# Second-norm arithmetic split between VectorE and GpSimd, and the tail of phase 2 overlapped with the start of phase 3

A Trainium2 kernel in raw Bass, reviewed for correctness before it was run.

## The reference

~~~python
import numpy as np
import jax
import jax.numpy as jnp
def _softmax(x, axis=-1):
    return jax.nn.softmax(x, axis=axis)
def _gelu(x):
    return jax.nn.gelu(x, approximate=True)
def _silu(x):
    return jax.nn.silu(x)
def _sigmoid(x):
    return jax.nn.sigmoid(x)
def _layernorm(x, axis=-1, eps=1e-05):
    m = jnp.mean(x, axis=axis, keepdims=True)
    v = jnp.var(x, axis=axis, keepdims=True)
    return (x - m) / jnp.sqrt(v + eps)
def _scatter_add(tgt, idx, src, axis=0):
    return tgt.at[idx].add(src)
def _segment_sum(src, seg, n):
    return jax.ops.segment_sum(src, seg, n)
kernel_name = 'mk_adj_resnorm_d2_adj_r2_af69b3'
def setup_inputs(seed: int=0):
    np.random.seed(seed)
    _w = jnp.asarray
    def _rec_inputs():
        import jax
        import jax.numpy as jnp
        _gk = jax.random.key(seed)
        x = -0.000929 + 1 * jax.random.normal(jax.random.fold_in(_gk, 1), (8, 2048, 64), jnp.float32)
        _a = jax.random.bernoulli(jax.random.fold_in(_gk, 2), 0.000976562, (8, 2048, 2048))
        _a = jnp.logical_or(_a, jnp.eye(2048, dtype=bool))
        _af = _a.astype(jnp.float32)
        _af = _af * jax.random.uniform(jax.random.fold_in(_gk, 3), (8, 2048, 2048), jnp.float32, 0.05, 1)
        adj = _af
        return (x, adj)
    x, adj = _rec_inputs()
    def _L0_gnn_setup():
        import jax, jax.numpy as jnp
        import numpy as np
        B, N, C, R = (4, 2048, 64, 16)
        EPS = 1e-12
        key = jax.random.key(seed)
        k_x, k_w, k_u = jax.random.split(key, 3)
        x = jax.random.normal(k_x, (B, N, C), dtype=jnp.float32)
        W = jax.random.uniform(k_w, (B, N, N), dtype=jnp.float32)
        U = 0.01 * jax.random.normal(k_u, (N, R), dtype=jnp.float32)
        w_scale = jnp.asarray(1.0, dtype=jnp.float32)
        return {'x': x, 'W': W, 'U': U, 'w_scale': w_scale}
    _L0_gnn_all = _L0_gnn_setup()
    _L0_gnn_in = {k: v for k, v in _L0_gnn_all.items() if k in ('U', 'w_scale')}
    del _L0_gnn_all
    def _L1_gnn_setup():
        import jax, jax.numpy as jnp
        import numpy as np
        key = jax.random.key(seed)
        k1, k2 = jax.random.split(key)
        B, N, D = (16, 1024, 64)
        nodes = jax.random.normal(k1, (B, N, D), dtype=jnp.float32)
        edges = jax.random.uniform(k2, (B, N, N), dtype=jnp.float32)
        return {'nodes': nodes, 'edges': edges}
    _L1_gnn_all = _L1_gnn_setup()
    _L1_gnn_in = {k: v for k, v in _L1_gnn_all.items() if k in ()}
    del _L1_gnn_all
    return {'x': x, 'adj': adj, 'L0_gnn_U': _L0_gnn_in['U'], 'L0_gnn_w_scale': _L0_gnn_in['w_scale']}
def reference(x, adj, L0_gnn_U, L0_gnn_w_scale):
    import jax
    import jax.numpy as jnp
    def _L0_gnn_ref(x, W, U, w_scale):
        import jax, jax.numpy as jnp
        import numpy as np
        B, N, C, R = (4, 2048, 64, 16)
        EPS = 1e-12
        Ws = 0.5 * (W + jnp.swapaxes(W, -1, -2))
        A = jax.nn.sigmoid(U @ U.T)
        K = Ws * A[None, :, :]
        deg = jnp.maximum(K.sum(axis=-1), EPS)
        d = jax.lax.rsqrt(deg)
        K = K * d[:, :, None] * d[:, None, :]
        return w_scale * jnp.einsum('bnm,bmc->bnc', K, x)
    def _L1_gnn_ref(nodes, edges):
        import jax, jax.numpy as jnp
        import numpy as np
        N = nodes.shape[1]
        A = edges + jnp.eye(N, dtype=edges.dtype)
        num = jnp.einsum('bij,bjd->bid', A, nodes)
        denom = jnp.sum(A, axis=2, keepdims=True)
        out = num / denom
        return jnp.where(jnp.isnan(out), jnp.zeros_like(out), out)
    x = _layernorm(x + _L0_gnn_ref(x, adj, L0_gnn_U, L0_gnn_w_scale), axis=-1)
    x = _layernorm(x + _L1_gnn_ref(x, adj), axis=-1)
    return x
_drawn_inputs = setup_inputs
def setup_inputs(seed=0):
    import zlib
    import numpy as np
    out = dict(_drawn_inputs(seed))
    spreads = {}
    factors = {'L0_gnn_U': 64.0}
    for name, (base, spread) in spreads.items():
        noise = np.random.default_rng([zlib.crc32(name.encode()), seed]).standard_normal(out[name].shape)
        drawn = base * np.exp(spread * noise) if base else spread * noise
        out[name] = jnp.asarray(drawn.astype(out[name].dtype))
    for name, factor in factors.items():
        out[name] = (out[name] * factor).astype(out[name].dtype)
    return out
~~~

## The kernel before

This version passed the check below.

Parts that the change does not touch are left out, as marked.

~~~python
from contextlib import ExitStack
import concourse.bass as bass
from concourse import mybir
ALU = mybir.AluOpType
ACT = mybir.ActivationFunctionType
F32 = mybir.dt.float32
BF16 = mybir.dt.bfloat16
AX = mybir.AxisListType
P = 128
B, N, C = 8, 2048, 64
R = 16
NB = N // P
G = 4
NG = NB // G
SW = G * P
EPS_DEG = 1e-12
EPS_LN = 1e-5
TERMS = 8
H, M, L = 0, 1, 2
STAT_PARTS = (H, M, H, M, L, H, L, M)
MOVE_PARTS = (H, H, M, M, H, L, M, L)
STRIPS = [(j, i, r) for j in range(NG) for i in range(j + 1) for r in range(G)]
NS = len(STRIPS)
STRIP_NO = {s: n for n, s in enumerate(STRIPS)}
SUMS_AFTER = {}
# ... lines 26 to 35 left out
SUM_ORDER = (2, 0, 1, 3)
COL_PARTS = [(_j, _h, G // 2) for _j in SUM_ORDER[:-1] for _h in (0, G // 2)] + [(NG - 1, 0, G)]
PART_AFTER = {STRIP_NO[(NG - 1, 0, 0)] + 1 + _n: _n for _n in range(len(COL_PARTS) - 1)}
KEEP_AFTER = {STRIP_NO[(NG - 1, 0, 0)] + 2 * _n + 4: _g for _n, _g in enumerate(SUM_ORDER[:-1])}
DEGREES_AT = {max([STRIP_NO[(NG - 1, _g, G - 1)] + 2] + [_s + 1 for _s in KEEP_AFTER if KEEP_AFTER[_s] == _g]): _g
              for _g in range(NG - 1)}
ROW_SUM_AFTER = {STRIP_NO[(1, 0, 1)] + _n: 2 * G + _n for _n in range(G)}
ROW_SUM_AFTER.update({STRIP_NO[(2, 0, 0)] + _n: 3 * G + _n for _n in range(G)})
LN2_START_AT = STRIP_NO[(2, 0, 0)]
LN2_MEAN_AFTER = STRIP_NO[(2, 1, 0)]
LN2_VAR_AFTER = STRIP_NO[(2, 2, 1)]
SUPERS = [(0, j) for j in (3, 0, 2, 1)] + [(i, j) for i in range(1, NG) for j in reversed(range(i, NG))]
ROW_END = [[s for s in SUPERS if s[0] == i][-1] for i in range(NG)]
EARLY = 2
EARLY_AFTER = {STRIP_NO[(NG - 1, 2, 1)] + _n: _n for _n in range(EARLY * G // 2)}
TURNS = [(i, j, r) for i, j in SUPERS for r in range(G) if not (i == j and r == G - 1)]
NT = len(TURNS)
P1_TURNS = [(i, j, r) for j in range(NG - 1) for i in range(j + 1) for r in range(G) if not (i == j and r == G - 1)]
P2_TURNS = [t for t in TURNS if t[1] == NG - 1]
_first = len([t for t in P1_TURNS if t[1] < NG - 2])
P1_TURN_AFTER = {STRIP_NO[(NG - 2, 0, 2)] + _n: _n for _n in range(_first)}
P1_TURN_AFTER.update({STRIP_NO[(NG - 1, 1, 1)] + _n: _first + _n for _n in range(len(P1_TURNS) - _first)})
TURN_BANK = [1 if t[1] < NG - 2 else 2 for t in P1_TURNS]
UPPER_AFTER = {STRIP_NO[(1, 0, 1)]: [(0, 1)], STRIP_NO[(1, 1, 1)]: [(0, 2)], STRIP_NO[(1, 1, G - 1)]: [(1, 2)]}
UP_STEPS = 3 + (NG - 1) + 2
LAST_TURN = {(i, j): n for n, (i, j, r) in enumerate(TURNS)}
K_AT = {}
_at = 0
for _i, _j in SUPERS:
    for _r in range(G):
        K_AT[(_i, _j, _r)] = _at
        _at += SW if _i != _j else SW - P * _r
K_COLS = _at
LAST_STEPS = 11
LN2_STEPS = 8
def build(nc, x, adj, u, w_scale, out, u_scratch):
    with ExitStack() as ctx:
        def sb(name, shape, dt=F32):
            return ctx.enter_context(nc.sbuf_tensor(name, shape, dt))
        def sem(name):
            return ctx.enter_context(nc.semaphore(name))
        w_sb = sb("w_sb", [P, NB, N])
        k_sb = sb("k_sb", [P, K_COLS])
        z_sb = sb("z_sb", [P, NB, C])
        u_stat = sb("u_stat", [P, N], BF16)
        colsum_sb = sb("colsum_sb", [P, SW])
        u_move = [colsum_sb[:, i * SW // 2:(i + 1) * SW // 2].bitcast(BF16) for i in range(2)]
        ident = sb("ident", [P, P])
        ones = sb("ones", [P, 32])
        pick = sb("pick", [P, 1])
        row_parts = sb("row_parts", [P, NB, NG])
        deg = sb("deg", [P, NB])
        d_sb = sb("d_sb", [P, NB])
        scaled_d = sb("scaled_d", [P, NB])
        w_low = sb("w_low", [P, NB])
        w_up = sb("w_up", [P, NG - 1, NB])
        denom = sb("denom", [P, NB])
        scale_sb = sb("scale_sb", [P, 1])
        minus_half = sb("minus_half", [P, NB])
        mean = sb("mean", [P, 2, G])
        var = sb("var", [P, 2, G])
# ... lines 97 to 99 left out
        acc_all = ctx.enter_context(nc.psum_tensor("acc", [P, NG, SW], F32))
        acc = [acc_all[:, c, :] for c in range(NG)]
        col_acc = [acc[c] for c in (0, 3, 2, 1)]
        ps_w = [ctx.enter_context(nc.psum_tensor(f"ps_w{i}", [P, SW], F32)) for i in range(2)]
        ps_a = [ctx.enter_context(nc.psum_tensor(f"ps_a{i}", [P, SW], F32)) for i in range(2)]
        x_res = k_sb[:, 0:NB * C].rearrange("p (n c) -> p n c", c=C)
        y_res = k_sb[:, NB * C:NB * C + SW]
        t_sb = [k_sb[:, NB * C + SW + i * G * C:NB * C + SW + (i + 1) * G * C].rearrange("p (n c) -> p n c", c=C)
                for i in range(2)]
        at23, at33 = K_AT[(NG - 2, NG - 1, 0)], K_AT[(NG - 1, NG - 1, 0)]
        y_four = [k_sb[:, at23 + i * SW:at23 + (i + 1) * SW] for i in range(NG)]
        sq2 = k_sb[:, at23:at23 + NB * C].rearrange("p (n c) -> p n c", c=C)
        res2 = k_sb[:, at33:at33 + NB * C].rearrange("p (n c) -> p n c", c=C)
        def in_w(row, cols, dt=F32):
            ap = w_sb[:, row, 0:cols]
            return ap if dt == F32 else ap.bitcast(dt)
        u_nat = in_w(12, NB * R).rearrange("p (n r) -> p n r", r=R)
        u_rest = w_sb[:, 12, 512:512 + NB * R].rearrange("p (n r) -> p n r", r=R)
        u_part = [w_sb[:, 12, 1024 + 128 * i:1024 + 128 * (i + 1)].bitcast(BF16).rearrange("p (n r) -> p n r", r=R)
                  for i in range(3)]
        ident_b = w_sb[:, 12, 1536:1600].bitcast(BF16)
        cat_stat = in_w(13, NB * P // 2, BF16).rearrange("p (n g r) -> p n g r", g=TERMS, r=R)
        cat_move = in_w(14, NB * P // 2, BF16).rearrange("p (n g r) -> p n g r", g=TERMS, r=R)
        move_all = in_w(15, N // 2, BF16)
        small_in = sem("small_in")
# ... lines 125 to 129 left out
        u_stored = sem("u_stored")
        w_row = [sem(f"w_row{n}") for n in range(NB)]
        w_col = {(i, j): sem(f"w_col{i}{j}") for j in range(NG) for i in range(j)}
        move_in = [sem(f"move_in{i}") for i in range(2)]
# ... lines 134 to 153 left out
        kt_ready = sem("kt_ready")
        kt_kept = sem("kt_kept")
        up_summed = sem("up_summed")
        wu_ready = sem("wu_ready")
        wu_kept = sem("wu_kept")
        wu1_ready = sem("wu1_ready")
        wu1_kept = sem("wu1_kept")
        scratch_free = sem("scratch_free")
        y_ready = sem("y_ready")
        y_out = [sem(f"y_out{i}") for i in (1, 2)]
        yn_ready = [sem(f"yn_ready{i}") for i in (1, 2)]
        ln_step = [sem(f"ln_step{i}") for i in (1, 2)]
        var_ready = [sem(f"var_ready{i}") for i in (1, 2)]
        rstd_ready = [sem(f"rstd_ready{i}") for i in (1, 2)]
# ... lines 168 to 197 left out
        def pe_p1_strip(pe, b, s):
# ... lines 199 to 202 left out
            if (i, r) == (0, 0):
                pe.wait_ge(low_summed, b * NB + (j + 1) * G)
            if s >= 2:
                pe.wait_ge(wt_kept, b * NS + s - 1)
# ... lines 207 to 217 left out
        def pe_colsum(pe, b3, b, i, j):
            rows = G if i < j else G - 1
            pe.wait_ge(k_ready, b * NS + STRIP_NO[(j, i, rows - 1)] + 1)
            if i == 0:
                if j == 0:
                    pe.wait_ge(acc0_zero, b + 1)
                elif b3 is not None:
                    pe.wait_ge(ln_step[1], b3 * LN2_STEPS + 2)
            for r in range(rows):
                rhs = k_strip(i, j, r) if i < j else k_turned(i, j, r)
# ... lines 228 to 233 left out
        def pe_colturn(pe, b, n):
            j, first, blocks = COL_PARTS[n]
            pe.wait_ge(col_out, b * len(COL_PARTS) + n + 1)
            for q in range(blocks):
                m = pe.matmul(col_acc[j][:, first + q:first + q + 1], colsum_sb[:, q * P:(q + 1) * P], pick[:, :],
                              start=True, stop=True)
            m.then_inc(col_turned, 1)
        def straight(i, j):
            return [(j, r % 2, i * G + r, k_strip(i, j, r), (P * r if i == j else 0)) for r in range(G)]
        def turned(i, j):
            if i != j:
                at = K_AT[(i, j, 0)]
# ... lines 246 to 252 left out
            return found
        def pe_products(pe, products, begun):
            for c, half, m, rhs, at in products:
                width = rhs.shape[-1] * (rhs.shape[1] if len(rhs.shape) == 3 else 1)
                mm = pe.matmul(acc[c][64 * half:64 * half + 64, at:at + width], z_sb[:, m, :], rhs,
                               start=(c, half) not in begun, stop=True, skip_group_check=True,
                               tile_position=(0, 64 * half))
                begun.add((c, half))
            return mm
        def pe_turn(pe, b, t):
            i, j, r = TURNS[t]
            c0, blocks = turned_cols(i, j, r)
            if t >= 2:
                pe.wait_ge(kt_kept, b * NT + t - 1)
            for q in range(blocks):
                m = pe.transpose(ps_a[t % 2][:, q * P:(q + 1) * P], k_turned(i, j, r)[:, q * P:(q + 1) * P], ident[:, :])
            m.then_inc(kt_ready, 1)
            if (i, j, r) in P2_TURNS:
                n = P2_TURNS.index((i, j, r))
                if n >= 2:
                    pe.wait_ge(wu_kept, b * len(P2_TURNS) + n - 1)
                for q in range(blocks):
                    m = pe.transpose(ps_w[n % 2][:, q * P:(q + 1) * P],
                                     w_sb[:, i * G + r, (c0 + q) * P:(c0 + q + 1) * P], ident[:, :])
                m.then_inc(wu_ready, 1)
        def pe_p1_turn(pe, b3, b, n):
            i, j, r = P1_TURNS[n]
            c0, blocks = turned_cols(i, j, r)
            if n == 0 and b3 is not None:
                pe.wait_ge(ln_step[1], b3 * LN2_STEPS + 2)
            if n == _first:
                pe.wait_ge(sums_kept, b * NG + 1)
            if n > 0:
                pe.wait_ge(wu1_kept, b * len(P1_TURNS) + n)
            for q in range(blocks):
                m = pe.transpose(acc[TURN_BANK[n]][:, q * P:(q + 1) * P],
                                 w_sb[:, i * G + r, (c0 + q) * P:(c0 + q + 1) * P], ident[:, :])
            m.then_inc(wu1_ready, 1)
        def pe_yn(pe, b, ln, c):
            pe.wait_ge(y_out[ln], b * NG + c + 1)
            for q in range(G):
                m = pe.transpose(acc[c][:, q * P:(q + 1) * P], (y_four[c] if ln else y_res)[:, q * P:(q + 1) * P],
                                 ident[:, :])
            m.then_inc(yn_ready[ln], 1)
        def pe_early(pe, b, n, begun):
            if n == 0:
                pe.wait_ge(z_ready, b * NG + 1)
                pe.wait_ge(sums_kept, b * NG + 3)
            i, j = SUPERS[n * 2 // G]
            r = n * 2 % G
            m = pe_products(pe, straight(i, j)[r:r + 2], begun)
            if r + 2 == G:
                m.then_inc(used_straight, 1)
        def pe_p2(pe, b, begun):
            pe.wait_ge(wt_kept, b * NS + NS)
            pe.wait_ge(k_ready, b * NS + NS)
            def finish(s):
                i, j = SUPERS[s]
                pe.wait_ge(kt_kept, b * NT + LAST_TURN[(i, j)] + 1)
                m = pe_products(pe, turned(i, j), begun)
                if s == 0:
                    m.then_inc(scratch_free, 1)
                if (i, j) == ROW_END[i]:
                    m.then_inc(y_ready, 1)
            for s, (i, j) in enumerate(SUPERS):
                if s >= EARLY:
                    pe_products(pe, straight(i, j), begun).then_inc(used_straight, 1)
                turns = [t for t in range(NT) if TURNS[t][:2] == (i, j)]
                for t in turns[:2]:
                    pe_turn(pe, b, t)
                    if t == 0:
                        pe_colturn(pe, b, len(COL_PARTS) - 1)
                if s == 1:
                    pe.wait_ge(z_ready, b * NG + NG)
                if s > 0:
                    finish(s - 1)
                for t in turns[2:]:
                    pe_turn(pe, b, t)
                if s > 0 and SUPERS[s - 1] == ROW_END[i - 1]:
                    pe_yn(pe, b, 0, i - 1)
            finish(len(SUPERS) - 1)
            pe_yn(pe, b, 0, NG - 1)
        def p3_products(k):
            pairs = [(m, c) for c in range(k + 1) for m in range(k * G, (k + 1) * G)]
            pairs += [(m, k) for m in range(k * G)]
            return [(c, m % 2, m, w_sb[:, c * G:(c + 1) * G, m * P:(m + 1) * P], 0) for m, c in pairs]
        def pe_last_p3(pe, b):
            pe.wait_ge(wu1_kept, (b + 1) * len(P1_TURNS))
            pe.wait_ge(wu_kept, (b + 1) * len(P2_TURNS))
            for c in range(NG):
                begun = set()
                for k in range(NG):
                    if c == 0:
                        pe.wait_ge(ln_ready[0], b * NG + k + 1)
                    m = pe_products(pe, [(c, m % 2, m, w_sb[:, c * G:(c + 1) * G, m * P:(m + 1) * P], 0)
                                         for m in range(k * G, (k + 1) * G)], begun)
                m.then_inc(freed, 1)
                if c > 0:
                    pe_yn(pe, b, 1, c - 1)
            pe_yn(pe, b, 1, NG - 1)
        def pe_w1(pe, b3, b1, p2_begun):
            begun = set()
            strips = list(range(NS)) if b1 is not None else []
            by_j = [[s for s in strips if STRIPS[s][0] == j] for j in range(NG)]
            if b1 is None:
                pe_last_p3(pe, b3)
                return
            if b3 is not None:
                pe.wait_ge(wu1_kept, (b3 + 1) * len(P1_TURNS))
                pe.wait_ge(wu_kept, (b3 + 1) * len(P2_TURNS))
                for k in range(NG):
                    pe.wait_ge(ln_ready[0], b3 * NG + k + 1)
                    products = p3_products(k)
                    among = by_j[k - 2] if k >= 2 else []
                    share = -(-len(products) // (len(among) + 1))
                    for n in range(len(among) + 1):
                        part = products[n * share:(n + 1) * share]
                        if part:
                            m = pe_products(pe, part, begun)
                            if (n + 1) * share >= len(products):
                                m.then_inc(freed, 1)
                        if n < len(among):
                            pe_p1_strip(pe, b1, among[n])
            if b1 is not None:
                for s in range(0 if b3 is None else STRIP_NO[(2, 0, 0)], NS):
                    pe_p1_strip(pe, b1, s)
                    if s == LN2_START_AT and b3 is not None:
                        for c in range(NG):
                            pe_yn(pe, b3, 1, c)
                    if s >= STRIP_NO[(2, 0, 2)]:
                        for i, j in SUMS_AFTER.get(s, ()):
                            pe_colsum(pe, b3, b1, i, j)
                    if s - 1 in PART_AFTER:
                        pe_colturn(pe, b1, PART_AFTER[s - 1])
                    if s in P1_TURN_AFTER:
                        pe_p1_turn(pe, b3, b1, P1_TURN_AFTER[s])
                    if s in EARLY_AFTER:
                        pe_early(pe, b1, EARLY_AFTER[s], p2_begun)
                pe_colsum(pe, b3, b1, NG - 1, NG - 1)
        def act_setup(act):
            for n in range(2 * NG):
                act.wait_ge(u_turned, n + 1)
# ... lines 395 to 413 left out
        def act_p1_turn(act, b, n):
            i, j, r = P1_TURNS[n]
            c0, blocks = turned_cols(i, j, r)
            if i < j and r == 0:
                act.wait_ge(up_summed, b * UP_STEPS + [(0, 1), (0, 2), (1, 2)].index((i, j)) + 1)
            act.wait_ge(wu1_ready, b * len(P1_TURNS) + n + 1)
            act.activation(w_sb[:, i * G + r, c0 * P:(c0 + blocks) * P], acc[TURN_BANK[n]][:, 0:blocks * P],
                           ACT.Copy).then_inc(wu1_kept, 1)
        def act_p1(act, b3, b):
            for s in range(NS):
# ... lines 424 to 428 left out
                if (i, r) == (0, 0) and j < 2:
                    for n in range(j * G, (j + 1) * G):
                        act_row_sum(act, b, n)
                if b3 is not None and s == LN2_START_AT:
                    for c in range(NG):
                        act_y_out(act, b3, 1, c)
# ... lines 435 to 440 left out
            if NS - 1 in P1_TURN_AFTER:
                act_p1_turn(act, b, P1_TURN_AFTER[NS - 1])
            act_col_out(act, b, len(COL_PARTS) - 1)
        def act_col_out(act, b, n):
            j, first, blocks = COL_PARTS[n]
            if first == 0:
                act.wait_ge(col_ready, b * NG + j + 1)
            if n > 0:
                act.wait_ge(col_turned, b * len(COL_PARTS) + n)
            act.activation(colsum_sb[:, 0:blocks * P], col_acc[j][:, first * P:(first + blocks) * P], ACT.Copy)\
             .then_inc(col_out, 1)
        def act_y_out(act, b, ln, c, last=False):
            if ln == 0:
                act.wait_ge(y_ready, b * NG + c + 1)
            else:
                act.wait_ge(freed, b * NG + (c + 1 if last else NG))
# ... lines 457 to 459 left out
        def act_p2(act, b):
            for t, (i, j, r) in enumerate(TURNS):
                act.wait_ge(used_straight, b * len(SUPERS) + SUPERS.index((i, j)) + 1)
                act.wait_ge(kt_ready, b * NT + t + 1)
                w = turned_cols(i, j, r)[1] * P
                act.activation(k_turned(i, j, r), ps_a[t % 2][:, 0:w], ACT.Copy).then_inc(kt_kept, 1)
                if i > 0 and j == NG - 1 and r == 1:
                    if i == 1:
                        act.wait_ge(scratch_free, b + 1)
                    act_y_out(act, b, 0, i - 1)
            act_y_out(act, b, 0, NG - 1)
# ... lines 471 to 520 left out
        def dve_keep_sums(v, b, g):
            v.wait_ge(col_turned, b * len(COL_PARTS) + min(2 * SUM_ORDER.index(g) + 2, len(COL_PARTS)))
            v.tensor_copy(of_group(deg, g), col_acc[g][:, 0:G]).then_inc(sums_kept, 1)
        def dve_degrees(v, b, g, step):
            done = (b * NG + g) * 3
            if step == 0:
                v.wait_ge(k_ready, b * NS + STRIP_NO[(NG - 1, g, G - 1)] + 1)
                v.tensor_reduce(of_group(d_sb, g), row_parts[:, g * G:(g + 1) * G, :], AX.X, ALU.add).then_inc(deg_step, 1)
            if step == 1:
                v.wait_ge(sums_kept, b * NG + SUM_ORDER.index(g) + 1)
                v.wait_ge(deg_step, done + 1)
                v.tensor_tensor(of_group(deg, g), of_group(deg, g), of_group(d_sb, g), ALU.add).then_inc(deg_step, 1)
            if step == 2:
                v.wait_ge(deg_step, done + 2)
                v.tensor_scalar(of_group(deg, g), of_group(deg, g), EPS_DEG, None, ALU.max).then_inc(deg_step, 1)
        def dve_upper_sums(v, b, i, j):
            if j < NG - 1:
# ... lines 538 to 540 left out
        def dve_p2(v, b):
            v.wait_ge(d_ready, (b + 1) * NG)
            v.tensor_scalar(scaled_d[:, :], d_sb[:, :], scale_sb[:, 0:1], None, ALU.mult).then_inc(scaled_ready, 1)
            for t, (i, j, r) in enumerate(TURNS):
                c0, blocks = turned_cols(i, j, r)
# ... lines 546 to 550 left out
                if j == NG - 1:
                    n = P2_TURNS.index((i, j, r))
                    v.wait_ge(wu_ready, b * len(P2_TURNS) + n + 1)
                    v.tensor_copy(w_sb[:, row, c0 * P:(c0 + blocks) * P],
                                  ps_w[n % 2][:, 0:blocks * P]).then_inc(wu_kept, 1)
                if t == LAST_TURN[(NG - 2, NG - 1)]:
                    v.tensor_reduce(denom[:, :], w_up.rearrange("p j n -> p n j"), AX.X, ALU.add).then_inc(up_summed, 1)
                if t == LAST_TURN[(NG - 2, NG - 2)]:
                    v.wait_ge(up_summed, (b + 1) * UP_STEPS - 1)
                    v.tensor_tensor(denom[:, :], denom[:, :], w_low[:, :], ALU.add).then_inc(up_summed, 1)
                if t == LAST_TURN[(NG - 1, NG - 1)]:
                    dve_denominator(v, b)
                if i > 0 and t == LAST_TURN[(i, NG - 1)]:
                    dve_ln1_center(v, b, i - 1)
                if 0 < i < NG - 1 and t == LAST_TURN[(i, NG - 1)] + 2:
                    dve_ln1_scale(v, b, i - 1)
            dve_ln1_scale(v, b, NG - 2)
            dve_ln1_center(v, b, NG - 1)
            dve_ln1_scale(v, b, NG - 1)
        def chunk(ap, c):
            return ap[:, c * G:(c + 1) * G, :]
        def spread(ap, n):
            return ap.unsqueeze(2).to_broadcast([P, n, C])
        def dve_variance(v, t, sq, mu, var_out, step, done, ready):
            n = t.shape[1]
            v.wait_ge(step, done)
            v.tensor_reduce(mu, t, AX.X, ALU.add).then_inc(step, 1)
            v.wait_ge(step, done + 1)
            v.tensor_scalar(mu, mu, 1.0 / C, None, ALU.mult).then_inc(step, 1)
            v.wait_ge(step, done + 2)
            v.tensor_tensor(t, t, spread(mu, n), ALU.subtract).then_inc(step, 1)
            v.wait_ge(step, done + 3)
            v.tensor_tensor(sq, t, t, ALU.mult).then_inc(step, 1)
            v.wait_ge(step, done + 4)
            v.tensor_reduce(var_out, sq, AX.X, ALU.add).then_inc(step, 1)
            v.wait_ge(step, done + 5)
            v.tensor_scalar(var_out, var_out, 1.0 / C, EPS_LN, ALU.mult, ALU.add).then_inc(ready, 1)
        def dve_ln1_center(v, b, c):
            t = t_sb[c % 2]
            yn = acc[c].rearrange("p (n h c) -> p n h c", h=2, c=C)
            sq = yn[:, :, 0, :]
            done = (b * NG + c) * 9
            v.wait_ge(yn_ready[0], b * NG + c + 1)
            v.wait_ge(scaled_ready, b + 1)
            v.tensor_copy(t, yn[:, :, 0, :]).then_inc(ln_step[0], 1)
            v.wait_ge(ln_step[0], done + 1)
            v.tensor_tensor(t, t, yn[:, :, 1, :], ALU.add).then_inc(ln_step[0], 1)
            v.wait_ge(ln_step[0], done + 2)
            v.tensor_tensor(t, t, spread(of_group(scaled_d, c), G), ALU.mult).then_inc(ln_step[0], 1)
            v.wait_ge(xres_in, b * 16 + 16)
            v.wait_ge(ln_step[0], done + 3)
            v.tensor_tensor(t, t, chunk(x_res, c), ALU.add).then_inc(ln_step[0], 1)
            dve_variance(v, t, sq, mean[:, c % 2, :], var[:, c % 2, :], ln_step[0], done + 4, var_ready[0])
        def dve_ln1_scale(v, b, c):
            v.wait_ge(rstd_ready[0], b * NG + c + 1)
            v.tensor_tensor(chunk(z_sb, c), t_sb[c % 2], spread(rstd[:, c % 2, :], G), ALU.mult).then_inc(ln_ready[0], 1)
        def dve_ln2_start(v, b):
            step, done = ln_step[1], b * LN2_STEPS
            yn = acc_all[:, :, :].rearrange("p g (n h c) -> p (g n) h c", h=2, c=C)
            v.wait_ge(yn_ready[1], b * NG + NG)
            v.tensor_tensor(res2, yn[:, :, 0, :], z_sb[:, :, :], ALU.add).then_inc(step, 1)
            v.wait_ge(step, done + 1)
            v.tensor_tensor(res2, res2, yn[:, :, 1, :], ALU.add).then_inc(step, 1)
        def dve_ln2_scale(v, b):
            step, done = ln_step[1], b * LN2_STEPS
            v.wait_ge(step, done + 2)
            v.memset(acc[0], 0.0).then_inc(acc0_zero, 1)
            v.tensor_tensor(res2, res2, spread(denom[:, :], NB), ALU.mult).then_inc(step, 1)
        def dve_ln2_no_nan(v, b):
            step, done = ln_step[1], b * LN2_STEPS
            v.wait_ge(step, done + 3)
            v.tensor_scalar(sq2, res2, 0.0, None, ALU.max).then_inc(step, 1)
            v.wait_ge(step, done + 4)
            v.scalar_tensor_tensor(out=res2, in0=res2, scalar=0.0, in1=sq2, op0=ALU.min, op1=ALU.add).then_inc(step, 1)
        def dve_ln2_mean(v, b):
            v.wait_ge(ln_pool, b * 3 + 1)
            v.tensor_reduce(mean2[:, :], res2, AX.X, ALU.add).then_inc(ln_step[1], 1)
            v.wait_ge(ln_step[1], b * LN2_STEPS + 6)
            v.tensor_scalar(mean2[:, :], mean2[:, :], 1.0 / C, None, ALU.mult).then_inc(ln_step[1], 1)
        def dve_ln2_var(v, b):
            v.wait_ge(ln_pool, b * 3 + 3)
            v.tensor_reduce(var2[:, :], sq2, AX.X, ALU.add).then_inc(ln_step[1], 1)
            v.wait_ge(ln_step[1], b * LN2_STEPS + 8)
            v.tensor_scalar(var2[:, :], var2[:, :], 1.0 / C, EPS_LN, ALU.mult, ALU.add).then_inc(var_ready[1], 1)
        def dve_last_ln2(v, b, c):
            t, sq, x1 = chunk(res2, c), chunk(sq2, c), chunk(z_sb, c)
            yn = acc[c].rearrange("p (n h c) -> p n h c", h=2, c=C)
            rows = slice(c * G, (c + 1) * G)
            done = c * LAST_STEPS
            v.wait_ge(yn_ready[1], b * NG + c + 1)
            v.tensor_tensor(t, yn[:, :, 0, :], x1, ALU.add).then_inc(last_step, 1)
            v.wait_ge(last_step, done + 1)
            v.tensor_tensor(t, t, yn[:, :, 1, :], ALU.add).then_inc(last_step, 1)
            v.wait_ge(last_step, done + 2)
            v.tensor_tensor(t, t, spread(denom[:, rows], G), ALU.mult).then_inc(last_step, 1)
            v.wait_ge(last_step, done + 3)
            v.tensor_scalar(sq, t, 0.0, None, ALU.max).then_inc(last_step, 1)
            v.wait_ge(last_step, done + 4)
            v.scalar_tensor_tensor(out=t, in0=t, scalar=0.0, in1=sq, op0=ALU.min, op1=ALU.add).then_inc(last_step, 1)
            v.wait_ge(last_step, done + 5)
            v.tensor_tensor(t, t, x1, ALU.add).then_inc(last_step, 1)
            dve_variance(v, t, sq, mean2[:, rows], var2[:, rows], last_step, done + 6, var_ready[1])
            v.wait_ge(rstd_ready[1], b + c + 1)
            v.tensor_tensor(t, t, spread(rstd2[:, rows], G), ALU.mult).then_inc(ln_ready[1], 1)
        def dve_denominator(v, b):
            v.wait_ge(up_summed, (b + 1) * UP_STEPS)
            v.tensor_scalar(denom[:, :], denom[:, :], 1.0, None, ALU.add).then_inc(den_step, 1)
            v.wait_ge(den_step, b * 2 + 1)
            v.reciprocal(denom[:, :], denom[:, :]).then_inc(den_step, 1)
            v.wait_ge(den_step, b * 2 + 2)
        def dve_w1(v, b3, b1):
# ... lines 662 to 667 left out
            for s in range(NS):
                if b3 is not None:
                    if s == STRIP_NO[(NG - 1, NG - 2, 0)]:
                        v.wait_ge(var_ready[1], b3 + 1)
                    if s == STRIP_NO[(NG - 1, NG - 1, 0)]:
                        v.wait_ge(out_stored, b3 * 16 + 16)
                if s in DEGREES_AT:
                    dve_degrees(v, b1, DEGREES_AT[s], 0)
                dve_s_strip(v, b1, s)
                if s in DEGREES_AT:
                    dve_degrees(v, b1, DEGREES_AT[s], 1)
                if s > 0:
                    dve_k_strip(v, b1, s - 1)
                if s in DEGREES_AT:
                    dve_degrees(v, b1, DEGREES_AT[s], 2)
                for i, j in UPPER_AFTER.get(s, ()):
                    dve_upper_sums(v, b1, i, j)
                if b3 is not None:
                    if s == LN2_START_AT:
                        dve_ln2_start(v, b3)
                    if s == LN2_START_AT + 1:
                        dve_ln2_scale(v, b3)
                    if s == LN2_START_AT + 2:
                        dve_ln2_no_nan(v, b3)
                    if s == LN2_MEAN_AFTER:
                        dve_ln2_mean(v, b3)
                    if s == LN2_VAR_AFTER:
                        dve_ln2_var(v, b3)
                if s in KEEP_AFTER:
                    dve_keep_sums(v, b1, KEEP_AFTER[s])
            dve_k_strip(v, b1, NS - 1)
            dve_degrees(v, b1, NG - 1, 0)
            dve_upper_sums(v, b1, 0, NG - 1)
            dve_keep_sums(v, b1, NG - 1)
            dve_degrees(v, b1, NG - 1, 1)
            dve_degrees(v, b1, NG - 1, 2)
        def pool_setup(g):
            g.memset(ident[:, :], 1.0).then_inc(ident_made, 1)
            g.wait_ge(ident_made, 1)
            g.affine_select(ident[:, :], ident[:, :], pattern=[[1, P]], compare_op=ALU.is_equal, fill=0.0,
                            base=0, channel_multiplier=-1).then_inc(ident_made, 1)
        def pool_z(g, b):
            g.wait_ge(z_in, b * 16 + 16)
            for n in range(NG):
                g.wait_ge(deg_step, (b * NG + n) * 3 + 3)
                g.tensor_tensor(of_group(d_sb, n), of_group(deg, n), minus_half[:, 0:G], ALU.pow).then_inc(d_ready, 1)
                g.wait_ge(d_ready, b * NG + n + 1)
                g.tensor_tensor(chunk(z_sb, n), chunk(z_sb, n), spread(of_group(d_sb, n), G), ALU.mult).then_inc(z_ready, 1)
        def pool_rstd1(g, b):
            for c in range(NG):
                g.wait_ge(var_ready[0], b * NG + c + 1)
                if c >= 2:
                    g.wait_ge(ln_ready[0], b * NG + c - 1)
                g.tensor_tensor(rstd[:, c % 2, :], var[:, c % 2, :], minus_half[:, 0:G],
                                ALU.pow).then_inc(rstd_ready[0], 1)
        def pool_ln2(g, b):
            g.wait_ge(ln_step[1], b * LN2_STEPS + 5)
            g.tensor_tensor(res2, res2, z_sb[:, :, :], ALU.add).then_inc(ln_pool, 1)
            g.wait_ge(ln_step[1], b * LN2_STEPS + 7)
            g.tensor_tensor(res2, res2, spread(mean2[:, :], NB), ALU.subtract).then_inc(ln_pool, 1)
            g.wait_ge(ln_pool, b * 3 + 2)
            g.tensor_tensor(sq2, res2, res2, ALU.mult).then_inc(ln_pool, 1)
            g.wait_ge(var_ready[1], b + 1)
            g.tensor_tensor(rstd2[:, :], var2[:, :], minus_half[:, :], ALU.pow).then_inc(rstd_ready[1], 1)
            g.wait_ge(rstd_ready[1], b + 1)
            g.tensor_tensor(res2, res2, spread(rstd2[:, :], NB), ALU.mult).then_inc(ln_ready[1], 1)
        def sp_w(sp, b, j):
            for n in range(j * G, (j + 1) * G):
                sp.dma_start(w_sb[:, n, 0:(j + 1) * SW], adj_v[b, :, n, 0:(j + 1) * SW]).then_inc(w_row[n], 16)
            for i in range(j):
                sp.dma_start(w_sb[:, i * G:(i + 1) * G, j * SW:(j + 1) * SW],
                             adj_v[b, :, i * G:(i + 1) * G, j * SW:(j + 1) * SW]).then_inc(w_col[(i, j)], 16)
        def sp_move(sp, b, j):
            sp.dma_start(u_move[j % 2], u_scratch[:, j * SW:(j + 1) * SW]).then_inc(move_in[j % 2], 16)
        def sp_w1(sp, b3, b1):
            if b3 is None:
                for j in range(2):
                    sp_w(sp, b1, j)
                sp.wait_ge(u_kept, NG)
# ... lines 747 to 759 left out
            if b1 is None:
                for c in range(NG):
                    sp.wait_ge(ln_ready[1], b3 + c + 1)
                    sp.dma_start(out_v[b3, :, c * G:(c + 1) * G, :], chunk(res2, c)).then_inc(out_stored, 16)
                return
            if b1 is not None:
# ... lines 766 to 771 left out
            sp.wait_ge(ln_ready[1], b3 + 1)
            sp.dma_start(out_v[b3, :, :, :], res2).then_inc(out_stored, 16)
            if b1 is not None:
                sp.dma_start(z_sb[:, :, :], x_v[b1, :, :, :]).then_inc(z_in, 16)
        def sp_p2(sp, b):
            sp.wait_ge(col_turned, (b + 1) * len(COL_PARTS))
            for j in range(2):
                sp_move(sp, b, j)
            sp.wait_ge(scratch_free, b + 1)
            sp.dma_start(x_res, x_v[b, :, :, :]).then_inc(xres_in, 16)
        block = ctx.enter_context(nc.Block())
        @block.tensor
        def _(pe):
            pe_setup(pe)
            pe.wait_ge(const_made, 9)
            pe.wait_ge(ident_made, 2)
            begun = set()
            pe_w1(pe, None, 0, begun)
            pe_p2(pe, 0, begun)
            with pe.Fori(0, B - 1, 1) as b:
                begun = set()
                pe_w1(pe, b, b + 1, begun)
                pe_p2(pe, b + 1, begun)
            pe_w1(pe, B - 1, None, set())
        @block.scalar
# ... lines 797 to 839 left out
def kernel(**inputs):
# ... lines 841 to 846 left out
    for name in ("x", "adj", "L0_gnn_U", "L0_gnn_w_scale"):
# ... lines 848 to 851 left out
        args.append(nc.dram_tensor(f"in_{name}", a.shape, _mybir.dt.from_np(a.dtype), kind="ExternalInput").ap())
    args.append(nc.dram_tensor("out_x", (B, N, C), F32, kind="ExternalOutput").ap())
    args.append(nc.dram_tensor("u_scratch", (P, N), BF16, kind="Internal").ap())
# ... lines 855 to 858 left out
~~~

## The change

The change takes the multiply by the reciprocal denominator in the second layer norm off VectorE and gives it to GpSimd, renumbering the `ln_step[1]` and `ln_pool` counts to match. On TensorE it pulls the last phase-2 group of products and its final turn out of `pe_p2` into `pe_p2_end`, issued after the first phase-3 products, so that TensorE has work while the last strips of K are being kept. The wait for the last turned columns of W moves to the first phase-3 step that reads those columns.

~~~diff
--- before.py
+++ after.py
@@ -66,9 +66,9 @@
         K_AT[(_i, _j, _r)] = _at
         _at += SW if _i != _j else SW - P * _r
 K_COLS = _at
 LAST_STEPS = 11
-LN2_STEPS = 8
+LN2_STEPS = 7
 def build(nc, x, adj, u, w_scale, out, u_scratch):
     with ExitStack() as ctx:
         def sb(name, shape, dt=F32):
             return ctx.enter_context(nc.sbuf_tensor(name, shape, dt))
@@ -302,19 +302,22 @@
             r = n * 2 % G
             m = pe_products(pe, straight(i, j)[r:r + 2], begun)
             if r + 2 == G:
                 m.then_inc(used_straight, 1)
+        def pe_finish(pe, b, s, begun):
+            i, j = SUPERS[s]
+            pe.wait_ge(kt_kept, b * NT + LAST_TURN[(i, j)] + 1)
+            m = pe_products(pe, turned(i, j), begun)
+            if s == 0:
+                m.then_inc(scratch_free, 1)
+            if (i, j) == ROW_END[i]:
+                m.then_inc(y_ready, 1)
+        def pe_p2_end(pe, b):
+            pe_finish(pe, b, len(SUPERS) - 1, {(NG - 1, 0), (NG - 1, 1)})
+            pe_yn(pe, b, 0, NG - 1)
         def pe_p2(pe, b, begun):
             pe.wait_ge(wt_kept, b * NS + NS)
             pe.wait_ge(k_ready, b * NS + NS)
-            def finish(s):
-                i, j = SUPERS[s]
-                pe.wait_ge(kt_kept, b * NT + LAST_TURN[(i, j)] + 1)
-                m = pe_products(pe, turned(i, j), begun)
-                if s == 0:
-                    m.then_inc(scratch_free, 1)
-                if (i, j) == ROW_END[i]:
-                    m.then_inc(y_ready, 1)
             for s, (i, j) in enumerate(SUPERS):
                 if s >= EARLY:
                     pe_products(pe, straight(i, j), begun).then_inc(used_straight, 1)
                 turns = [t for t in range(NT) if TURNS[t][:2] == (i, j)]
@@ -324,27 +327,28 @@
                         pe_colturn(pe, b, len(COL_PARTS) - 1)
                 if s == 1:
                     pe.wait_ge(z_ready, b * NG + NG)
                 if s > 0:
-                    finish(s - 1)
+                    pe_finish(pe, b, s - 1, begun)
                 for t in turns[2:]:
                     pe_turn(pe, b, t)
                 if s > 0 and SUPERS[s - 1] == ROW_END[i - 1]:
                     pe_yn(pe, b, 0, i - 1)
-            finish(len(SUPERS) - 1)
-            pe_yn(pe, b, 0, NG - 1)
         def p3_products(k):
             pairs = [(m, c) for c in range(k + 1) for m in range(k * G, (k + 1) * G)]
             pairs += [(m, k) for m in range(k * G)]
             return [(c, m % 2, m, w_sb[:, c * G:(c + 1) * G, m * P:(m + 1) * P], 0) for m, c in pairs]
         def pe_last_p3(pe, b):
             pe.wait_ge(wu1_kept, (b + 1) * len(P1_TURNS))
-            pe.wait_ge(wu_kept, (b + 1) * len(P2_TURNS))
             for c in range(NG):
                 begun = set()
                 for k in range(NG):
                     if c == 0:
                         pe.wait_ge(ln_ready[0], b * NG + k + 1)
+                    if (c, k) == (0, 1):
+                        pe_p2_end(pe, b)
+                    if (c, k) == (0, NG - 1):
+                        pe.wait_ge(wu_kept, (b + 1) * len(P2_TURNS))
                     m = pe_products(pe, [(c, m % 2, m, w_sb[:, c * G:(c + 1) * G, m * P:(m + 1) * P], 0)
                                          for m in range(k * G, (k + 1) * G)], begun)
                 m.then_inc(freed, 1)
                 if c > 0:
@@ -358,11 +362,12 @@
                 pe_last_p3(pe, b3)
                 return
             if b3 is not None:
                 pe.wait_ge(wu1_kept, (b3 + 1) * len(P1_TURNS))
-                pe.wait_ge(wu_kept, (b3 + 1) * len(P2_TURNS))
                 for k in range(NG):
                     pe.wait_ge(ln_ready[0], b3 * NG + k + 1)
+                    if k == NG - 1:
+                        pe.wait_ge(wu_kept, (b3 + 1) * len(P2_TURNS))
                     products = p3_products(k)
                     among = by_j[k - 2] if k >= 2 else []
                     share = -(-len(products) // (len(among) + 1))
                     for n in range(len(among) + 1):
@@ -372,8 +377,10 @@
                             if (n + 1) * share >= len(products):
                                 m.then_inc(freed, 1)
                         if n < len(among):
                             pe_p1_strip(pe, b1, among[n])
+                    if k == 0:
+                        pe_p2_end(pe, b3)
             if b1 is not None:
                 for s in range(0 if b3 is None else STRIP_NO[(2, 0, 0)], NS):
                     pe_p1_strip(pe, b1, s)
                     if s == LN2_START_AT and b3 is not None:
@@ -610,28 +617,26 @@
             v.wait_ge(yn_ready[1], b * NG + NG)
             v.tensor_tensor(res2, yn[:, :, 0, :], z_sb[:, :, :], ALU.add).then_inc(step, 1)
             v.wait_ge(step, done + 1)
             v.tensor_tensor(res2, res2, yn[:, :, 1, :], ALU.add).then_inc(step, 1)
-        def dve_ln2_scale(v, b):
-            step, done = ln_step[1], b * LN2_STEPS
-            v.wait_ge(step, done + 2)
+        def dve_clear_acc0(v, b):
+            v.wait_ge(ln_step[1], b * LN2_STEPS + 2)
             v.memset(acc[0], 0.0).then_inc(acc0_zero, 1)
-            v.tensor_tensor(res2, res2, spread(denom[:, :], NB), ALU.mult).then_inc(step, 1)
         def dve_ln2_no_nan(v, b):
             step, done = ln_step[1], b * LN2_STEPS
+            v.wait_ge(ln_pool, b * 4 + 1)
+            v.tensor_scalar(sq2, res2, 0.0, None, ALU.max).then_inc(step, 1)
             v.wait_ge(step, done + 3)
-            v.tensor_scalar(sq2, res2, 0.0, None, ALU.max).then_inc(step, 1)
-            v.wait_ge(step, done + 4)
             v.scalar_tensor_tensor(out=res2, in0=res2, scalar=0.0, in1=sq2, op0=ALU.min, op1=ALU.add).then_inc(step, 1)
         def dve_ln2_mean(v, b):
-            v.wait_ge(ln_pool, b * 3 + 1)
+            v.wait_ge(ln_pool, b * 4 + 2)
             v.tensor_reduce(mean2[:, :], res2, AX.X, ALU.add).then_inc(ln_step[1], 1)
-            v.wait_ge(ln_step[1], b * LN2_STEPS + 6)
+            v.wait_ge(ln_step[1], b * LN2_STEPS + 5)
             v.tensor_scalar(mean2[:, :], mean2[:, :], 1.0 / C, None, ALU.mult).then_inc(ln_step[1], 1)
         def dve_ln2_var(v, b):
-            v.wait_ge(ln_pool, b * 3 + 3)
+            v.wait_ge(ln_pool, b * 4 + 4)
             v.tensor_reduce(var2[:, :], sq2, AX.X, ALU.add).then_inc(ln_step[1], 1)
-            v.wait_ge(ln_step[1], b * LN2_STEPS + 8)
+            v.wait_ge(ln_step[1], b * LN2_STEPS + 7)
             v.tensor_scalar(var2[:, :], var2[:, :], 1.0 / C, EPS_LN, ALU.mult, ALU.add).then_inc(var_ready[1], 1)
         def dve_last_ln2(v, b, c):
             t, sq, x1 = chunk(res2, c), chunk(sq2, c), chunk(z_sb, c)
             yn = acc[c].rearrange("p (n h c) -> p n h c", h=2, c=C)
@@ -685,10 +690,10 @@
                 if b3 is not None:
                     if s == LN2_START_AT:
                         dve_ln2_start(v, b3)
                     if s == LN2_START_AT + 1:
-                        dve_ln2_scale(v, b3)
-                    if s == LN2_START_AT + 2:
+                        dve_clear_acc0(v, b3)
+                    if s == LN2_START_AT + 3:
                         dve_ln2_no_nan(v, b3)
                     if s == LN2_MEAN_AFTER:
                         dve_ln2_mean(v, b3)
                     if s == LN2_VAR_AFTER:
@@ -720,13 +725,15 @@
                     g.wait_ge(ln_ready[0], b * NG + c - 1)
                 g.tensor_tensor(rstd[:, c % 2, :], var[:, c % 2, :], minus_half[:, 0:G],
                                 ALU.pow).then_inc(rstd_ready[0], 1)
         def pool_ln2(g, b):
-            g.wait_ge(ln_step[1], b * LN2_STEPS + 5)
+            g.wait_ge(ln_step[1], b * LN2_STEPS + 2)
+            g.tensor_tensor(res2, res2, spread(denom[:, :], NB), ALU.mult).then_inc(ln_pool, 1)
+            g.wait_ge(ln_step[1], b * LN2_STEPS + 4)
             g.tensor_tensor(res2, res2, z_sb[:, :, :], ALU.add).then_inc(ln_pool, 1)
-            g.wait_ge(ln_step[1], b * LN2_STEPS + 7)
+            g.wait_ge(ln_step[1], b * LN2_STEPS + 6)
             g.tensor_tensor(res2, res2, spread(mean2[:, :], NB), ALU.subtract).then_inc(ln_pool, 1)
-            g.wait_ge(ln_pool, b * 3 + 2)
+            g.wait_ge(ln_pool, b * 4 + 3)
             g.tensor_tensor(sq2, res2, res2, ALU.mult).then_inc(ln_pool, 1)
             g.wait_ge(var_ready[1], b + 1)
             g.tensor_tensor(rstd2[:, :], var2[:, :], minus_half[:, :], ALU.pow).then_inc(rstd_ready[1], 1)
             g.wait_ge(rstd_ready[1], b + 1)
~~~

## The check

The check is the build for the chip, then a run in the instruction-level simulator with its race detector on. The run must end, and the outputs must be finite and agree with the reference within bounds. The ways it can end:

A. it passes
B. a data race: two accesses to the same memory (SBUF, PSUM or DRAM) that nothing orders, a PSUM bank conflict among them
C. a semaphore race: a wait that different increments can meet, or an increment or clear that is not ordered with a wait and can change what the wait sees
D. deadlock or hang: instructions wait on each other for ever, whether the build finds the cycle, the simulator stops, or the run times out
E. NaN or inf turns up in an output or on the way
F. wrong values: finite, but they differ from the reference by more than the check allows
G. a read of memory that was never written or still holds another tile's data, or an access out of bounds
H. the build refuses the kernel: no space, an operand or instruction that the hardware rules do not allow, or a check of the builder such as low-precision accumulation
I. the chip stops the program with an error

## The review, before the run

**LN2 counts.** `ln_step[1]` now gets 2 increments in `dve_ln2_start`, 2 in `dve_ln2_no_nan`, 2 in `dve_ln2_mean` and 1 in `dve_ln2_var`. That is 7, equal to `LN2_STEPS`. GpSimd raises `ln_pool` four times: multiply, add, subtract, square.
- Pool waits +2, +4 and +6. VectorE waits `b * 4 + 1`, `+ 2` and `+ 4`, and its own +3, +5 and +7.
- Each wait names the increment just before it, and each semaphore has one incrementing engine.
- The visible PE waits on `b3 * LN2_STEPS + 2` keep their meaning.
- `no_nan` runs at `LN2_START_AT + 3` and the mean at `STRIP_NO[(2, 1, 0)]`, which is +4, so VectorE's order is right and no cycle forms.

**`denom` and `res2`.** Pool now reads `denom`. VectorE waited for `den_step` before it issued `dve_ln2_start`, so `ln_step[1] >= b*7+2` covers the reciprocal. The next write of `denom` is in the next `dve_p2`, after VectorE waited for `ln_pool`. `res2` alternates between the engines with a wait each way. The broadcast multiply has the same form as Pool's existing `rstd2` multiply.

**`acc[0]` memset.** It still waits for +2, after both reads of `acc_all`, and PE still waits for `acc0_zero`.

**Moved phase-2 end.** `p3_products(0)` writes only `acc[0]`, after `ln_ready[0]` reaches `b3*NG+1`, so the first norm has finished with that bank.
- The delayed products of (3,3) accumulate in `acc[3]`, another bank, so the start flags in `acc[0]` leave its written bits alone.
- The fixed set `{(NG - 1, 0), (NG - 1, 1)}` is right, because `straight(0, 3)` began both halves.
- `z_sb` chunk 3 still holds the scaled input. `dve_ln1_scale(3)` needs `yn_ready[0]` at 4, which follows these products.

**Deadlock.** PE's k=0 needs `wu1_kept` from phase 1 and the first `ln_ready[0]`. Neither depends on the last `y_ready`. ACT's last `act_y_out` and VectorE's `dve_ln1_center(3)` then wait for `pe_p2_end`, which PE reaches before it needs the fourth `ln_ready[0]`. In `pe_last_p3` the call sits before the k=1 products, also ahead of the wait for 4.

**Later `wu_kept` wait.** The phase-2 turns write only column group 3 of `w_sb`. `p3_products(k)` reads that group only at k=3, and `pe_last_p3` first reads it at (0, 3). Both now wait there. `freed` for k=0..2 lets DMAs refill L-shapes without column group 3.

**Least trusted place: `ps_w`.** The old wait also protected `ps_w`. Strips of the next batch run at k=2 (`by_j[0]`, four strips) and appear to turn into `ps_w[s % 2]`, before the new wait.
- There are 15 P2 turns. PE has explicitly waited only for the first 13, so copies n=13 (`ps_w[1]`) and n=14 (`ps_w[0]`) are in question.
- At k=2 PE waits for `ln_ready[0] >= b3*NG+3`. That third increment comes from `dve_ln1_scale(v, b, NG - 2)`, after the whole turn loop in VectorE's order, so both copies precede it.
- The ordering rests on in-order completion on one engine. The Trainium skill's PSUM page calls the VectorE and ScalarE queues strict FIFO.
- The passing version appears to rely on the same kind of ordering. ACT's read of `acc[2]` for the last of 21 P1 turns has no visible `wu1_kept` wait before phase 2 writes `acc[2]` in `straight(0, 2)`. Only later ACT increments (`col_out`, `kt_kept`) cover it.
- `ps_a` is covered explicitly by the `kt_kept` wait in `pe_finish`.

**Other PSUM overlap.** At k=0 VectorE may work in `acc[2]` while PE writes `acc[0]` and then `acc[3]`. At k=1 PE writes `acc[0]` and `acc[1]` while VectorE may use `acc[2]` or `acc[3]`. No bank is shared.

**Numerics and build.** The values and the order of sums within each bank are unchanged. No buffer is added, and every operand form was already in use.

Chances: A 86%, B 7%, C 1%, D 2%, E 1%, F 1%, G 1%, H 1%, I 0%.

Forecast: A.

## The result

The version passed the check.

## Why

The version passed. No earlier try and no run with a part left out is shown, so the reasons below are read from the code, and every slip named here is not run.

**Renumbered counts.** `ln_step[1]` gets 2 increments in `dve_ln2_start`, 2 in `dve_ln2_no_nan`, 2 in `dve_ln2_mean` and 1 in `dve_ln2_var`, which makes `LN2_STEPS = 7`. `ln_pool` gets four: multiply, add, subtract, square.
- Had `LN2_STEPS` stayed 8, trip b=1 would enter with a count of 7. The first add in `dve_ln2_start` makes it 8, and the next wait asks for 1*8+1 = 9, so VectorE would stop for ever.
- Had `ln_pool` kept a base of `b * 3`, `dve_ln2_mean` at b=1 would wait for 5. The multiply already makes 5, so the reduction could read `res2` before the add of `z_sb`.

**`denom` and `res2`.** GpSimd's multiply waits for `b * LN2_STEPS + 2`. VectorE reaches that count after `v.wait_ge(den_step, b * 2 + 2)`, so the reciprocal has landed. VectorE waits for `ln_pool` before it goes on, and so before the next `dve_p2` writes `denom`. `res2` passes between the engines with a wait each way.

**Position of `pe_p2_end`.** In PE's order it follows the k=0 products and precedes the k=3 wait for `ln_ready[0]` at `b3 * NG + 4`. VectorE gives that fourth count in `dve_ln1_scale(v, b, NG - 1)`. The call comes after `dve_ln1_center(v, b, NG - 1)`, which waits for the fourth `yn_ready[0]` from `pe_p2_end`. Placed after the k loop, PE would wait for VectorE and VectorE for PE. Each batch gets the call once: seven trips of the loop, then `pe_last_p3`.

**Accumulation in `acc[3]`.** The products that the change puts ahead of the delayed ones are those of k=0, all in `acc[0]`. Their start flags clear bits in that bank alone. The literal `{(NG - 1, 0), (NG - 1, 1)}` holds because `straight(0, 3)` began both halves. An empty set there would restart the sums and give wrong values.

**Columns of `w_sb`.** Phase-2 turns are those with `t[1] == NG - 1`, and PE reads their blocks from column group 3. `p3_products(k)` reads column groups up to k, so only k=3 needs the moved wait. In `pe_last_p3` the first such read is at (0, 3), where the wait now stands.

**`ps_w`.** There are 4+4+4+3 = 15 phase-2 turns. For n=14 PE waits for `b * 15 + 13`, so the last two copies have no explicit wait in the printed code before the strips issued at k=2. By then PE has passed `ln_ready[0]` at `b3 * NG + 3`. VectorE gives that in `dve_ln1_scale(v, b, NG - 2)`, after the turn loop that holds every copy. Strips moved to k=1 would have only the second count of `ln_ready[0]` behind them. VectorE issues that one inside the loop, before the (3,3) copies.

**Not settled.** `turned_cols`, part of `turned`, the output of `pe_p1_strip`, parts of the VectorE, ScalarE and SP functions, and every engine block but TensorE's are left out. Their part is inferred from names and the visible callers. Whether the race detector accepted `ps_w` through VectorE's order or through a left-out wait is not shown, and neither is any gain in time.

## On a chip

The visible order for `ps_w` needs the last two VectorE copies to have finished when a later VectorE instruction raises `ln_ready[0]`. The Trainium skill's page "PSUM — Partial Sum Buffer" calls that queue strict FIFO and says engine-attached increments fire on completion, but no chip run of this kernel is shown. If the order failed there, the same page says a TensorE write meeting a VectorE read in one bank and quadrant raises an error and can corrupt the read.

## The review in hindsight

The forecast was right. The deciding step was to ask what else the moved `wu_kept` wait had protected. Besides the columns of `w_sb`, it stood before the reuse of `ps_w`. The review counted 15 turns against a last explicit wait of 13, found the two uncovered copies, and closed the gap with the third `ln_ready[0]`, which VectorE issues after its turn loop. It named this as the least trusted place and kept 7% on a race.

The placement of `pe_p2_end` was also traced properly, against the engine that gives the fourth `ln_ready[0]`.

The sentence "At k=0 VectorE may work in `acc[2]` while PE writes `acc[0]` and then `acc[3]`" holds, though its reason is not given. The first `ln_ready[0]` count alone would leave VectorE free to be in `acc[1]`. But for n=14 PE had waited for 13 counts of `wu_kept`, and VectorE issues the copy that gives the 13th, for (3,3,0), after `dve_ln1_center` of chunk 1. By VectorE's order it has left `acc[1]` by then.

## What to carry to other kernels

When a wait is moved later, list every buffer it protected, not only the one it is named for. Here the wait for turned columns also guarded two PSUM scratch banks, and in the printed code another counter takes over.

When steps move between engines, recount the increments per trip and check each wait at trip b=1, where a wrong base first shows. When one engine's work is postponed, find the first wait in its own later code that depends on that work, and keep the work ahead of it.
